# Finer-grained startup loads, output stores and TensorE waits, with attention and weight-split work moved within the schedule

A Trainium2 kernel in raw Bass, reviewed for correctness before it was run.

## The reference

~~~python
import numpy as np
import jax
import jax.numpy as jnp
def _softmax(x, axis=-1):
    return jax.nn.softmax(x, axis=axis)
def _gelu(x):
    return jax.nn.gelu(x, approximate=True)
def _silu(x):
    return jax.nn.silu(x)
def _sigmoid(x):
    return jax.nn.sigmoid(x)
def _layernorm(x, axis=-1, eps=1e-05):
    m = jnp.mean(x, axis=axis, keepdims=True)
    v = jnp.var(x, axis=axis, keepdims=True)
    return (x - m) / jnp.sqrt(v + eps)
def _scatter_add(tgt, idx, src, axis=0):
    return tgt.at[idx].add(src)
def _segment_sum(src, seg, n):
    return jax.ops.segment_sum(src, seg, n)
kernel_name = 'mk_adj_preln_d1_adj_r2_957e18'
def setup_inputs(seed: int=0):
    np.random.seed(seed)
    _w = jnp.asarray
    def _rec_inputs():
        import jax
        import jax.numpy as jnp
        _gk = jax.random.key(seed)
        x = -0.0002928 + 1 * jax.random.normal(jax.random.fold_in(_gk, 1), (16, 512, 256), jnp.float32)
        _a = jax.random.bernoulli(jax.random.fold_in(_gk, 2), 0.015625, (512, 512))
        _af = _a.astype(jnp.float32)
        adj = _af
        return (x, adj)
    x, adj = _rec_inputs()
    def _L0_gnn_setup():
        import jax, jax.numpy as jnp
        import numpy as np
        B, N, D, H = (4, 1024, 256, 8)
        HD = D // H
        key = jax.random.key(seed)
        ks = jax.random.split(key, 10)
        x = jax.random.normal(ks[0], (B, N, D), dtype=jnp.float32)
        adj = (jax.random.uniform(ks[1], (N, N)) < 0.1).astype(jnp.float32)
        s = 1.0 / np.sqrt(D)
        Wq = jax.random.normal(ks[2], (D, D), dtype=jnp.float32) * s
        Wk = jax.random.normal(ks[3], (D, D), dtype=jnp.float32) * s
        Wv = jax.random.normal(ks[4], (D, D), dtype=jnp.float32) * s
        Wo = jax.random.normal(ks[5], (D, D), dtype=jnp.float32) * s
        bq = jnp.zeros((D,), jnp.float32)
        bk = jnp.zeros((D,), jnp.float32)
        bv = jnp.zeros((D,), jnp.float32)
        bo = jnp.zeros((D,), jnp.float32)
        return {'x': x, 'adj': adj, 'Wq': Wq, 'bq': bq, 'Wk': Wk, 'bk': bk, 'Wv': Wv, 'bv': bv, 'Wo': Wo, 'bo': bo}
    _L0_gnn_all = _L0_gnn_setup()
    _L0_gnn_in = {k: v for k, v in _L0_gnn_all.items() if k in ('Wq', 'bq', 'Wk', 'bk', 'Wv', 'bv', 'Wo', 'bo')}
    del _L0_gnn_all
    return {'x': x, 'adj': adj, 'L0_gnn_Wq': _L0_gnn_in['Wq'], 'L0_gnn_bq': _L0_gnn_in['bq'], 'L0_gnn_Wk': _L0_gnn_in['Wk'], 'L0_gnn_bk': _L0_gnn_in['bk'], 'L0_gnn_Wv': _L0_gnn_in['Wv'], 'L0_gnn_bv': _L0_gnn_in['bv'], 'L0_gnn_Wo': _L0_gnn_in['Wo'], 'L0_gnn_bo': _L0_gnn_in['bo']}
def reference(x, adj, L0_gnn_Wq, L0_gnn_bq, L0_gnn_Wk, L0_gnn_bk, L0_gnn_Wv, L0_gnn_bv, L0_gnn_Wo, L0_gnn_bo):
    import jax
    import jax.numpy as jnp
    def _L0_gnn_ref(x, adj, Wq, bq, Wk, bk, Wv, bv, Wo, bo):
        import jax, jax.numpy as jnp
        import numpy as np
        B, N, D, H = (4, 1024, 256, 8)
        HD = D // H
        b, n, d = x.shape
        q = (x @ Wq + bq).reshape(b, n, H, HD)
        k = (x @ Wk + bk).reshape(b, n, H, HD)
        v = (x @ Wv + bv).reshape(b, n, H, HD)
        scores = jnp.einsum('bqhd,bkhd->bhqk', q, k) / jnp.sqrt(jnp.float32(HD))
        scores = scores + (1.0 - adj)[None, None, :, :] * -1000000000.0
        attn = jax.nn.softmax(scores, axis=-1)
        out = jnp.einsum('bhqk,bkhd->bqhd', attn, v).reshape(b, n, d)
        return out @ Wo + bo
    h = jnp.maximum(_layernorm(x, axis=-1), 0.0)
    x = x + _L0_gnn_ref(h, adj, L0_gnn_Wq, L0_gnn_bq, L0_gnn_Wk, L0_gnn_bk, L0_gnn_Wv, L0_gnn_bv, L0_gnn_Wo, L0_gnn_bo)
    return x
_drawn_inputs = setup_inputs
def setup_inputs(seed=0):
    import zlib
    import numpy as np
    out = dict(_drawn_inputs(seed))
    spreads = {'L0_gnn_bq': (0.0, 0.724),
     'L0_gnn_bk': (0.0, 0.8),
     'L0_gnn_bv': (0.0, 0.1),
     'L0_gnn_bo': (0.0, 0.1)}
    factors = {}
    for name, (base, spread) in spreads.items():
        noise = np.random.default_rng([zlib.crc32(name.encode()), seed]).standard_normal(out[name].shape)
        drawn = base * np.exp(spread * noise) if base else spread * noise
        out[name] = jnp.asarray(drawn.astype(out[name].dtype))
    for name, factor in factors.items():
        out[name] = (out[name] * factor).astype(out[name].dtype)
    return out
~~~

## The kernel before

This version passed the check below.

~~~python
import math
from contextlib import ExitStack
import concourse.bass as bass
from concourse import mybir
HEADS = 8
MASKED = 1e9
EPS = 1e-5
def gnn_attention(nc, x, adj, Wq, bq, Wk, bk, Wv, bv, Wo, bo, out):
    fp32 = mybir.dt.float32
    fp32r = mybir.dt.float32r
    ALU = mybir.AluOpType
    ACT = mybir.ActivationFunctionType
    B, N, D = x.shape
    P = 128
    HD = D // HEADS
    TT = N // P
    DT = D // P
    G = P // HD
    UNITS = HEADS * TT
    GU = G * TT
    SCALE = 1.0 / math.sqrt(HD)
    LAG = 3
    SB = 2
    TB = 3
    STEPS = 6
    SR = 4
    assert N == 512 and D == 256 and UNITS == 32 and GU == 16
    JOB_AT = {0: "cq1b", 1: "ck1a", 2: "ck1b", 5: "cv0a", 6: "cv0b", 7: "cv1a", 8: "cv1b",
              9: "nh0", 11: "nh1", 13: "ps1", 15: "nq0a", 16: "nq0b", 17: "nk0a", 18: "nk0b",
              20: "po0a", 21: "po0b", 22: "po1a", 23: "po1b", 28: "cs0", 31: "nq1a"}
    EARLY = 9
    NEXT = {"p": -1, "c": 0, "n": 1}
    OFFSET = {j[1:3]: NEXT[j[0]] for j in JOB_AT.values() if j[3:] != "a"}
    JOBS = list(OFFSET)
    BANK = {j: i % 2 for i, j in enumerate(JOBS)}
    PV_AT = {4: (1, 0), 10: (1, 1), 12: (1, 2), 14: (1, 3), 24: (0, 0), 25: (0, 1), 26: (0, 2), 30: (0, 3)}
    TAKER = [1 if (u + LAG) % 2 == 0 or u + LAG in (5, 21, 27) else 0 for u in range(UNITS)]
    FIRST = [[TAKER.index(by, g * GU) for g in range(DT)] for by in range(2)]
    x_tiles = x.rearrange("b (t p) d -> b p t d", p=P)
    out_tiles = out.rearrange("b (t p) d -> b p t d", p=P)
    ctx = ExitStack()
    with ctx:
        def sb(name, shape, dt=fp32):
            return ctx.enter_context(nc.sbuf_tensor(name, shape, dt))
        def sem(name):
            return ctx.enter_context(nc.semaphore(name))
        ident = sb("ident", [P, P])
        mask = sb("mask", [P, TT, N])
        w_raw = {w: sb(f"w{w}_raw", [P, DT, D]) for w in "qkvo"}
        w_hi = {w: sb(f"w{w}_hi", [P, DT, D], fp32r) for w in "qkvo"}
        w_lo = {w: sb(f"w{w}_lo", [P, DT, D], fp32r) for w in "qkvo"}
        b_col = {w: sb(f"b{w}_col", [P, DT]) for w in "qk"}
        bv_row = sb("bv_row", [P, D])
        bo_row = sb("bo_row", [P, D])
        x_in = sb("x_in", [P, TT, D])
        stats = sb("stats", [P, TT, 6])
        mean_var = sb("mean_var", [P, TT, 2])
        var_eps = sb("var_eps", [P, TT])
        minus_half = sb("minus_half", [P, TT])
        rs_guess = sb("rs_guess", [P, TT])
        rs_square = sb("rs_square", [P, TT])
        rs_error = sb("rs_error", [P, TT])
        rs_factor = sb("rs_factor", [P, TT])
        rstd = sb("rstd", [P, TT])
        normed = sb("normed", [P, TT, D])
        hT_hi = sb("hT_hi", [P, DT, N], fp32r)
        hT_lo = sb("hT_lo", [P, DT, N], fp32r)
        parts = [sb(f"parts{g}", [P, 4, N], fp32r) for g in range(DT)]
        part_hi = {f"{w}{g}": parts[g][:, i, :] for g in range(DT) for w, i in (("q", 0), ("k", 3))}
        part_lo = {f"{w}{g}": parts[g][:, i, :] for g in range(DT) for w, i in (("q", 1), ("k", 2))}
        stacks = [sb(f"stacks{g}", [P, 2, G, N], fp32r) for g in range(DT)]
        v_sb = [sb(f"v_sb{i}", [P, TT, D]) for i in range(2)]
        scores = sb("scores", [P, SR, N])
        neg_max = sb("neg_max", [P, UNITS])
        probs = sb("probs", [P, SR, N])
        row_sum = sb("row_sum", [P, UNITS])
        row_inv = sb("row_inv", [P, UNITS])
        probsT = [sb(f"probsT{g}", [P, G, TT, N]) for g in range(DT)]
        inv_wide = sb("inv_wide", [P, TT, P])
        inv_spread = sb("inv_spread", [P, N])
        attnT = sb("attnT", [P, N])
        attnT_hi = [sb(f"attnT_hi{g}", [P, N], fp32r) for g in range(DT)]
        attnT_lo = [sb(f"attnT_lo{g}", [P, N], fp32r) for g in range(DT)]
        y = sb("y", [P, TT, D])
        def bank(name):
            return ctx.enter_context(nc.psum_tensor(name, [P, N], fp32))
        ps_scores = [bank(f"ps_scores{i}") for i in range(SB)]
        ps_turn = [bank(f"ps_turn{i}") for i in range(TB)]
        ps_attn = bank("ps_attn")
        ps_job = [bank(f"ps_job{i}") for i in range(2)]
        loaded = {n: sem(f"loaded_{n}") for n in ("Wq", "Wk", "Wv", "Wo", "bqk", "bv", "bo", "adj")}
        ident_ready = sem("ident_ready")
        consts_ready = sem("consts_ready")
        scaled_ready = sem("scaled_ready")
        split_hi_ready = sem("split_hi_ready")
        weights_ready = sem("weights_ready")
        x_loaded = sem("x_loaded")
        res_loaded = sem("res_loaded")
        stats_ready = sem("stats_ready")
        mean_var_ready = sem("mean_var_ready")
        rs_step = sem("rs_step")
        normed_ready = sem("normed_ready")
        res_ready = sem("res_ready")
        job_done = {j: sem(f"job_done_{j}") for j in JOBS}
        job_hi = {j: sem(f"job_hi_{j}") for j in JOBS if j[0] in "qkh"}
        job_taken = {j: sem(f"job_taken_{j}") for j in JOBS}
        stacked = [[sem(f"stacked{g}_{j}") for j in range(G)] for g in range(DT)]
        scores_done = sem("scores_done")
        masked_ready = sem("masked_ready")
        probs_ready = sem("probs_ready")
        turned = sem("turned")
        turn_taken = [sem("turn_taken_dve"), sem("turn_taken_act")]
        inv_ready = [sem(f"inv_ready{g}") for g in range(DT)]
        inv_widened = [sem(f"inv_widened{g}") for g in range(DT)]
        attn_done = [sem(f"attn_done{g}") for g in range(DT)]
        attn_hi_ready = [sem(f"attn_hi_ready{g}") for g in range(DT)]
        attn_split = [sem(f"attn_split{g}") for g in range(DT)]
        attn_ready = [sem(f"attn_ready{g}") for g in range(DT)]
        stored = sem("stored")
        def taken(b, u, by):
            return b * TAKER.count(by) + TAKER[:u].count(by)
        def job_before(b, j):
            at = (b - OFFSET[j]) * len(JOBS) + JOBS.index(j) - 2
            while at > -len(JOBS):
                before = JOBS[at % len(JOBS)]
                its = at // len(JOBS) + OFFSET[before]
                if has(its):
                    return before, its
                at -= 2
            return j, -1
        def wait(eng, s, value):
            if not isinstance(value, int) or value > 0:
                eng.wait_ge(s, value)
        def has(b):
            return 0 <= b < B
        def split_attention(eng, b, g):
            wait(eng, attn_ready[g], b + 1)
            wait(eng, job_done["o1"], b)
            eng.tensor_copy(attnT_hi[g][:, :], attnT[:, :]).then_inc(attn_hi_ready[g], 1)
            wait(eng, attn_hi_ready[g], b + 1)
            eng.tensor_tensor(attnT_lo[g][:, :], attnT[:, :], attnT_hi[g][:, :].bitcast(fp32),
                              ALU.subtract).then_inc(attn_split[g], 1)
        block = ctx.enter_context(nc.Block())
        @block.sync
        def _(sp):
            sp.dma_start(x_in[:, :, :], x_tiles[0]).then_inc(x_loaded, 16)
            def load_weight(w, src):
                sp.dma_start(w_raw[w][:, :, :], src.rearrange("(t p) n -> p t n", p=P)).then_inc(loaded["W" + w], 16)
            load_weight("k", Wk)
            load_weight("q", Wq)
            for w, src in (("q", bq), ("k", bk)):
                sp.dma_start(b_col[w][:, :], src.rearrange("(t p) -> p t", p=P),
                             allow_slow_non_contiguous=True).then_inc(loaded["bqk"], 16)
            sp.dma_start(mask[:, :, :], adj.rearrange("(t p) k -> p t k", p=P)).then_inc(loaded["adj"], 16)
            load_weight("v", Wv)
            sp.dma_start(bv_row[:, :], bv.partition_broadcast(P)).then_inc(loaded["bv"], 16)
            load_weight("o", Wo)
            sp.dma_start(bo_row[:, :], bo.partition_broadcast(P)).then_inc(loaded["bo"], 16)
            def stack_up(b, g):
                wait(sp, scores_done, (b - 1) * UNITS + (g + 1) * GU)
                wait(sp, job_taken[f"q{g}"], b + 1)
                wait(sp, job_taken[f"k{g}"], b + 1)
                for j in range(G):
                    for r, (a, z, step) in enumerate(((0, 4, 3), (0, 3, 2), (1, 4, 2), (1, 3, 1))):
                        sp.dma_start(stacks[g][r * HD:(r + 1) * HD, :, j, :].bitcast(fp32),
                                     parts[g][j * HD:(j + 1) * HD, a:z:step, :].bitcast(fp32)).then_inc(stacked[g][j], 16)
            def load_x(b):
                wait(sp, normed_ready, b * TT)
                sp.dma_start(x_in[:, :, :], x_tiles[b]).then_inc(x_loaded, 16)
            def load_residual(b):
                wait(sp, stored, 16 * b)
                sp.dma_start(y[:, :, :], x_tiles[b]).then_inc(res_loaded, 16)
            def store(b):
                wait(sp, job_taken["o0"], b + 1)
                wait(sp, job_taken["o1"], b + 1)
                sp.dma_start(out_tiles[b], y[:, :, :]).then_inc(stored, 16)
            for b in range(-1, B + 1):
                if has(b - 1):
                    load_residual(b - 1)
                if has(b):
                    stack_up(b, 1)
                if has(b + 2):
                    load_x(b + 2)
                if has(b + 1):
                    stack_up(b + 1, 0)
                if has(b - 1):
                    store(b - 1)
            sp.wait_ge(stored, 16 * B)
        @block.gpsimd
        def _(pool):
            pool.memset(ident[:, :], 0.0).then_inc(ident_ready, 1)
            pool.wait_ge(ident_ready, 1)
            pool.affine_select(out=ident[:, :], in_=ident[:, :], compare_op=ALU.not_equal, fill=1.0,
                               base=0, pattern=[[-1, P]], channel_multiplier=1).then_inc(ident_ready, 1)
            pool.memset(minus_half[:, :], -0.5).then_inc(consts_ready, 1)
            pool.wait_ge(consts_ready, 1)
            def inverse_deviation(b):
                done = b * STEPS
                wait(pool, mean_var_ready, (b + 1) * TT)
                pool.tensor_scalar(var_eps[:, :], mean_var[:, :, 1], EPS, None, ALU.add).then_inc(rs_step, 1)
                wait(pool, rs_step, done + 1)
                pool.tensor_tensor(rs_guess[:, :], var_eps[:, :], minus_half[:, :], ALU.pow).then_inc(rs_step, 1)
                wait(pool, rs_step, done + 2)
                pool.tensor_tensor(rs_square[:, :], rs_guess[:, :], rs_guess[:, :], ALU.mult).then_inc(rs_step, 1)
                wait(pool, rs_step, done + 3)
                pool.tensor_tensor(rs_error[:, :], rs_square[:, :], var_eps[:, :], ALU.mult).then_inc(rs_step, 1)
                wait(pool, rs_step, done + 4)
                pool.tensor_scalar(rs_factor[:, :], rs_error[:, :], -0.5, 1.5, ALU.mult, ALU.add).then_inc(rs_step, 1)
                wait(pool, rs_step, done + 5)
                pool.tensor_tensor(rstd[:, :], rs_guess[:, :], rs_factor[:, :], ALU.mult).then_inc(rs_step, 1)
            def norm(b):
                wait(pool, rs_step, (b + 1) * STEPS)
                wait(pool, job_done["h1"], b)
                for t in range(TT):
                    pool.tensor_scalar(normed[:, t, :], x_in[:, t, :], mean_var[:, t, 0:1], rstd[:, t:t + 1],
                                       ALU.subtract, ALU.mult).then_inc(normed_ready, 1)
            def residual(b):
                wait(pool, res_loaded, 16 * (b + 1))
                pool.wait_ge(loaded["bo"], 16)
                pool.tensor_tensor(y[:, :, :], y[:, :, :],
                                   bo_row[:, :].unsqueeze(1).to_broadcast([P, TT, D]), ALU.add).then_inc(res_ready, 1)
            def widen(b, g):
                wait(pool, inv_ready[g], b + 1)
                wait(pool, job_done[f"s{1 - g}"], b + g)
                inv = row_inv[:, g * GU:(g + 1) * GU].rearrange("p (i t) -> p t i", t=TT)
                pool.tensor_copy(inv_wide[:, :, :].rearrange("p t (i d) -> p t i d", d=HD),
                                 inv.unsqueeze(3).to_broadcast([P, TT, G, HD])).then_inc(inv_widened[g], 1)
            inverse_deviation(0)
            for b in range(-1, B + 1):
                if has(b - 1):
                    residual(b - 1)
                    widen(b - 1, 1)
                    split_attention(pool, b - 1, 0)
                    if b - 1 < B - 1:
                        split_attention(pool, b - 1, 1)
                if has(b):
                    widen(b, 0)
                if has(b + 2):
                    inverse_deviation(b + 2)
                    norm(b + 2)
        @block.tensor
        def _(pe):
            pe.wait_ge(ident_ready, 2)
            def score(b, u):
                g, j, t = u // GU, u % GU // TT, u % TT
                if t == 0:
                    wait(pe, stacked[g][j], (b + 1) * 16 * G)
                wait(pe, masked_ready, b * UNITS + u + 1 - SB)
                pe.matmul(ps_scores[(b * UNITS + u) % SB][:, :], stacks[g][:, 0, j, t * P:(t + 1) * P], stacks[g][:, 1, j, :],
                          start=True, stop=True).then_inc(scores_done, 1)
            def turn(b, u):
                wait(pe, probs_ready, b * UNITS + u + 1)
                last = (u - TB) % UNITS
                by = TAKER[last]
                wait(pe, turn_taken[by], taken(b if u >= TB else b - 1, last + 1, by))
                for k in range(TT):
                    mm = pe.transpose(ps_turn[(b * UNITS + u) % TB][:, k * P:(k + 1) * P], probs[:, (b * UNITS + u) % SR, k * P:(k + 1) * P],
                                      ident[:, :])
                mm.then_inc(turned, 1)
            def attend(b, g, k):
                if k == 0:
                    for by in range(2):
                        wait(pe, turn_taken[by], taken(b, (g + 1) * GU, by))
                    wait(pe, job_taken["v0"], b + 1)
                    wait(pe, job_taken["v1"], b + 1)
                    wait(pe, attn_ready[1 - g], b + g)
                for j in range(G):
                    h = g * G + j
                    mm = pe.matmul(ps_attn[j * HD:(j + 1) * HD, :], v_sb[b % 2][:, k, h * HD:(h + 1) * HD],
                                   probsT[g][:, j, k, :], start=(k == 0), stop=(k == TT - 1))
                if k == TT - 1:
                    mm.then_inc(attn_done[g], 1)
            def split_products(dst, pairs, first=True, last=True):
                todo = [(a, r) for (ah, al), (rh, rl) in pairs for a, r in ((ah, rh), (ah, rl), (al, rh))]
                for n, (a, r) in enumerate(todo):
                    mm = pe.matmul(dst, a, r, start=(first and n == 0), stop=(last and n == len(todo) - 1))
                return mm
            def job(b, j, halves):
                kind, n = j[0], int(j[1])
                dst = ps_job[BANK[j]]
                if 0 in halves:
                    before, its = job_before(b, j)
                    wait(pe, job_taken[before], its + 1)
                if kind == "h":
                    wait(pe, normed_ready, (b + 1) * TT)
                    for t in range(TT):
                        mm = pe.transpose(dst[:, t * P:(t + 1) * P], normed[:, t, n * P:(n + 1) * P], ident[:, :])
                elif kind in "qk":
                    wait(pe, weights_ready, 2)
                    wait(pe, job_taken["h0"], b + 1)
                    wait(pe, job_taken["h1"], b + 1)
                    cols = slice(n * P, (n + 1) * P)
                    for d in halves:
                        mm = split_products(dst[:, :], [((w_hi[kind][:, d, cols], w_lo[kind][:, d, cols]),
                                                         (hT_hi[:, d, :], hT_lo[:, d, :]))], d == 0, d == DT - 1)
                elif kind == "v":
                    wait(pe, weights_ready, 3)
                    for i in halves:
                        rows = slice((2 * n + i) * P, (2 * n + i + 1) * P)
                        mm = split_products(dst[:, i * D:(i + 1) * D],
                                            [((hT_hi[:, d, rows], hT_lo[:, d, rows]),
                                              (w_hi["v"][:, d, :], w_lo["v"][:, d, :])) for d in range(DT)])
                elif kind == "s":
                    wait(pe, inv_widened[n], b + 1)
                    for t in range(TT):
                        mm = pe.transpose(dst[:, t * P:(t + 1) * P], inv_wide[:, t, :], ident[:, :])
                elif kind == "o":
                    wait(pe, weights_ready, 4)
                    for g in range(DT):
                        wait(pe, attn_split[g], b + 1)
                    for i in halves:
                        rows = slice((2 * n + i) * P, (2 * n + i + 1) * P)
                        mm = split_products(dst[:, i * D:(i + 1) * D],
                                            [((attnT_hi[g][:, rows], attnT_lo[g][:, rows]),
                                              (w_hi["o"][:, g, :], w_lo["o"][:, g, :])) for g in range(DT)])
                if 1 in halves:
                    mm.then_inc(job_done[j], 1)
            def side_work(b, slot):
                if slot in JOB_AT:
                    j, half = JOB_AT[slot][1:3], JOB_AT[slot][3:]
                    its = b + NEXT[JOB_AT[slot][0]]
                    if has(its):
                        job(its, j, {"": (0, 1), "a": (0,), "b": (1,)}[half])
            for b in range(-1, B + 1):
                for slot in range(UNITS):
                    if has(b):
                        score(b, slot)
                    if slot in PV_AT:
                        g, k = PV_AT[slot]
                        if has(b - g):
                            attend(b - g, g, k)
                    its = b if slot >= LAG else b - 1
                    if has(its):
                        turn(its, (slot - LAG) % UNITS)
                    if b != 0 or slot >= EARLY:
                        side_work(b, slot)
                if b == -1:
                    for slot in range(EARLY):
                        side_work(0, slot)
        @block.vector
        def _(dve):
            def masked(b, u):
                wait(dve, scores_done, b * UNITS + u + 1)
                wait(dve, probs_ready, b * UNITS + u - SR + 1)
                dve.tensor_tensor_reduce(scores[:, (b * UNITS + u) % SR, :], ps_scores[(b * UNITS + u) % SB][:, :], mask[:, u % TT, :], 1.0, 3e38,
                                         ALU.add, ALU.min, neg_max[:, u:u + 1]).then_inc(masked_ready, 1)
            def take_turned(b, u):
                g, j, t = u // GU, u % GU // TT, u % TT
                wait(dve, turned, b * UNITS + u + 1)
                if u == FIRST[0][g]:
                    wait(dve, attn_done[g], b)
                dve.tensor_copy(probsT[g][:, j, :, t * P:(t + 1) * P],
                                ps_turn[(b * UNITS + u) % TB][:, :].rearrange("p (k q) -> p k q", q=P)).then_inc(turn_taken[0], 1)
            def low_part(b, j):
                w, g = j[0], int(j[1])
                wait(dve, job_hi[j], b + 1)
                dve.scalar_tensor_tensor(out=part_lo[j], in0=ps_job[BANK[j]][:, :], scalar=b_col[w][:, g:g + 1],
                                         in1=part_hi[j].bitcast(fp32), op0=ALU.add,
                                         op1=ALU.subtract).then_inc(job_taken[j], 1)
            def low_h(b, j):
                d = int(j[1])
                wait(dve, job_hi[j], b + 1)
                dve.scalar_tensor_tensor(out=hT_lo[:, d, :], in0=ps_job[BANK[j]][:, :], scalar=0.0,
                                         in1=hT_hi[:, d, :].bitcast(fp32), op0=ALU.max,
                                         op1=ALU.subtract).then_inc(job_taken[j], 1)
            def take_v(b, j):
                n = int(j[1])
                wait(dve, job_done[j], b + 1)
                wait(dve, attn_done[1], b - 1)
                dve.tensor_tensor(v_sb[b % 2][:, 2 * n:2 * n + 2, :], ps_job[BANK[j]][:, :].rearrange("p (t n) -> p t n", n=D),
                                  bv_row[:, :].unsqueeze(1).to_broadcast([P, 2, D]), ALU.add).then_inc(job_taken[j], 1)
            def invert(b, g):
                wait(dve, probs_ready, b * UNITS + (g + 1) * GU)
                wait(dve, inv_widened[g], b)
                dve.reciprocal(row_inv[:, g * GU:(g + 1) * GU], row_sum[:, g * GU:(g + 1) * GU]).then_inc(inv_ready[g], 1)
            def normalize(b, g):
                wait(dve, attn_done[g], b + 1)
                wait(dve, job_taken[f"s{g}"], b + 1)
                wait(dve, attn_split[1 - g], b + g)
                dve.tensor_tensor(attnT[:, :], ps_attn[:, :], inv_spread[:, :], ALU.mult).then_inc(attn_ready[g], 1)
                if b == B - 1 and g == 1:
                    split_attention(dve, b, g)
            def take_out(b, j):
                n = int(j[1])
                wait(dve, job_done[j], b + 1)
                wait(dve, res_ready, b + 1)
                dve.tensor_tensor(y[:, 2 * n:2 * n + 2, :], ps_job[BANK[j]][:, :].rearrange("p (t n) -> p t n", n=D),
                                  y[:, 2 * n:2 * n + 2, :], ALU.add).then_inc(job_taken[j], 1)
            def moments(b, t):
                if t == 0:
                    wait(dve, x_loaded, (b + 1) * 16)
                    wait(dve, normed_ready, b * TT)
                dve.bn_stats(stats[:, t, :], x_in[:, t, :]).then_inc(stats_ready, 1)
            def aggregate(b, t):
                wait(dve, stats_ready, b * TT + t + 1)
                dve.bn_aggr(mean_var[:, t, :], stats[:, t, :]).then_inc(mean_var_ready, 1)
            SIDE = {0: (normalize, -1, 0), 2: (low_part, 0, "q1"), 4: (low_part, 0, "k1"), 8: (take_v, 0, "v0"),
                    9: (invert, -1, 1), 10: (take_v, 0, "v1"), 12: (low_h, 1, "h0"), 14: (low_h, 1, "h1"),
                    16: (normalize, -1, 1), 18: (low_part, 1, "q0"), 20: (low_part, 1, "k0"),
                    22: (take_out, -1, "o0"), 24: (take_out, -1, "o1"), 25: (invert, 0, 0)}
            MOMENTS = {26: 0, 27: 1, 28: 2, 29: 3}
            def side_work(b, slot):
                if slot in SIDE:
                    step, off, what = SIDE[slot]
                    if has(b + off):
                        step(b + off, what)
            def weight_low(w, n):
                dve.wait_ge(split_hi_ready, n)
                dve.tensor_tensor(w_lo[w][:, :, :], w_raw[w][:, :, :], w_hi[w][:, :, :].bitcast(fp32),
                                  ALU.subtract).then_inc(weights_ready, 1)
            for t in range(TT):
                moments(0, t)
                if t > 0:
                    aggregate(0, t - 1)
            aggregate(0, TT - 1)
            dve.wait_ge(loaded["Wq"], 16)
            dve.tensor_scalar(w_raw["q"][:, :, :], w_raw["q"][:, :, :], -SCALE, None, ALU.mult).then_inc(scaled_ready, 1)
            weight_low("k", 1)
            dve.wait_ge(scaled_ready, 1)
            weight_low("q", 2)
            dve.wait_ge(loaded["bqk"], 32)
            dve.tensor_scalar(b_col["q"][:, :], b_col["q"][:, :], -SCALE, None, ALU.mult).then_inc(scaled_ready, 1)
            dve.wait_ge(rs_step, STEPS)
            for t in range(TT):
                dve.tensor_scalar(normed[:, t, :], x_in[:, t, :], mean_var[:, t, 0:1], rstd[:, t:t + 1],
                                  ALU.subtract, ALU.mult).then_inc(normed_ready, 1)
            dve.wait_ge(loaded["adj"], 16)
            dve.tensor_scalar(mask[:, :, :], mask[:, :, :], 1.0, -MASKED, ALU.subtract, ALU.mult).then_inc(scaled_ready, 1)
            for b in range(-1, B + 1):
                for slot in range(UNITS):
                    if has(b):
                        masked(b, slot)
                    u = (slot - LAG) % UNITS
                    its = b if slot >= LAG else b - 1
                    if has(its) and TAKER[u] == 0:
                        take_turned(its, u)
                    if b != 0 or slot >= EARLY + 3:
                        side_work(b, slot)
                    if slot in MOMENTS and has(b + 2):
                        moments(b + 2, MOMENTS[slot])
                    if slot - 1 in MOMENTS and has(b + 2):
                        aggregate(b + 2, MOMENTS[slot - 1])
                if b == -1:
                    weight_low("v", 3)
                    dve.wait_ge(loaded["bv"], 16)
                    for slot in range(EARLY + 3):
                        side_work(0, slot)
                    weight_low("o", 4)
                    dve.wait_ge(scaled_ready, 3)
        @block.scalar
        def _(act):
            for w in "kqvo":
                act.wait_ge(loaded["W" + w], 16)
                if w == "q":
                    act.wait_ge(scaled_ready, 1)
                act.activation(w_hi[w][:, :, :], w_raw[w][:, :, :], ACT.Copy).then_inc(split_hi_ready, 1)
            act.wait_ge(scaled_ready, 2)
            def exponential(b, u):
                wait(act, masked_ready, b * UNITS + u + 1)
                wait(act, turned, b * UNITS + u - SR + 1)
                if u % GU == 0:
                    wait(act, inv_ready[u // GU], b)
                act.activation(probs[:, (b * UNITS + u) % SR, :], scores[:, (b * UNITS + u) % SR, :], ACT.Exp, bias=neg_max[:, u:u + 1],
                               scale=-1.0, accum_out=row_sum[:, u:u + 1]).then_inc(probs_ready, 1)
            def take_turned(b, u):
                g, j, t = u // GU, u % GU // TT, u % TT
                wait(act, turned, b * UNITS + u + 1)
                if u == FIRST[1][g]:
                    wait(act, attn_done[g], b)
                act.activation(probsT[g][:, j, :, t * P:(t + 1) * P],
                               ps_turn[(b * UNITS + u) % TB][:, :].rearrange("p (k q) -> p k q", q=P),
                               ACT.Copy).then_inc(turn_taken[1], 1)
            def high_part(b, j):
                w, g = j[0], int(j[1])
                wait(act, job_done[j], b + 1)
                for head in range(G):
                    wait(act, stacked[g][head], b * 16 * G)
                act.activation(part_hi[j], ps_job[BANK[j]][:, :], ACT.Identity,
                               bias=b_col[w][:, g:g + 1]).then_inc(job_hi[j], 1)
            def high_h(b, j):
                d = int(j[1])
                wait(act, job_done[j], b + 1)
                wait(act, job_done["v1"], b)
                act.activation(hT_hi[:, d, :], ps_job[BANK[j]][:, :], ACT.Relu).then_inc(job_hi[j], 1)
            def take_spread(b, g):
                j = f"s{g}"
                wait(act, job_done[j], b + 1)
                wait(act, attn_ready[1 - g], b + g)
                act.activation(inv_spread[:, :], ps_job[BANK[j]][:, :], ACT.Copy).then_inc(job_taken[j], 1)
            SIDE = {1: (high_part, 0, "q1"), 3: (high_part, 0, "k1"), 11: (high_h, 1, "h0"),
                    13: (high_h, 1, "h1"), 15: (take_spread, -1, 1), 17: (high_part, 1, "q0"),
                    19: (high_part, 1, "k0"), 29: (take_spread, 0, 0)}
            def side_work(b, slot):
                if slot in SIDE:
                    step, off, what = SIDE[slot]
                    if has(b + off):
                        step(b + off, what)
            for b in range(-1, B + 1):
                for slot in range(UNITS):
                    if has(b):
                        exponential(b, slot)
                    u = (slot - LAG) % UNITS
                    its = b if slot >= LAG else b - 1
                    if has(its) and TAKER[u] == 1:
                        take_turned(its, u)
                    if b != 0 or slot >= EARLY:
                        side_work(b, slot)
                if b == -1:
                    for slot in range(EARLY):
                        side_work(0, slot)
_INS = ['x', 'adj', 'L0_gnn_Wq', 'L0_gnn_bq', 'L0_gnn_Wk', 'L0_gnn_bk', 'L0_gnn_Wv', 'L0_gnn_bv', 'L0_gnn_Wo',
        'L0_gnn_bo']
def kernel(**inputs):
    import numpy as _np
    import concourse.bacc as _bacc
    from concourse import mybir as _mybir
    from concourse.bass_utils import run_bass_kernel_spmd as _run
    nc = _bacc.Bacc("TRN2", target_bir_lowering=False, num_devices=1)
    arrays, args = {}, []
    for name in _INS:
        a = _np.ascontiguousarray(inputs[name])
        arrays[f"in_{name}_dram"] = a
        args.append(nc.dram_tensor(f"in_{name}_dram", a.shape, _mybir.dt.from_np(a.dtype), kind="ExternalInput").ap())
    args.append(nc.dram_tensor("out_0_dram", arrays["in_x_dram"].shape, _mybir.dt.float32, kind="ExternalOutput").ap())
    gnn_attention(nc, *args)
    r = _run(nc, [arrays], core_ids=[0])
    return r.results[0]["out_0_dram"]
~~~

## The change

The change aims to shorten the prologue and tail of the hand-synchronised attention kernel. The first input batch arrives as four tile loads with their own semaphores, so moments start on the first tile, and each output batch is stored in two halves as soon as each half is ready. TensorE waits for normalised tiles and transposed halves one at a time, and runs the probability transpose of a slot before that slot's attention matmuls. The low part of Wo is computed after batch 0, since its first use is in the following trip.

~~~diff
--- before.py
+++ after.py
@@ -94,8 +94,9 @@
         scaled_ready = sem("scaled_ready")
         split_hi_ready = sem("split_hi_ready")
         weights_ready = sem("weights_ready")
         x_loaded = sem("x_loaded")
+        x_first = [sem(f"x_first{t}") for t in range(TT)]
         res_loaded = sem("res_loaded")
         stats_ready = sem("stats_ready")
         mean_var_ready = sem("mean_var_ready")
         rs_step = sem("rs_step")
@@ -142,9 +143,10 @@
                               ALU.subtract).then_inc(attn_split[g], 1)
         block = ctx.enter_context(nc.Block())
         @block.sync
         def _(sp):
-            sp.dma_start(x_in[:, :, :], x_tiles[0]).then_inc(x_loaded, 16)
+            for t in range(TT):
+                sp.dma_start(x_in[:, t, :], x_tiles[0][:, t, :]).then_inc(x_first[t], 16)
             def load_weight(w, src):
                 sp.dma_start(w_raw[w][:, :, :], src.rearrange("(t p) n -> p t n", p=P)).then_inc(loaded["W" + w], 16)
             load_weight("k", Wk)
             load_weight("q", Wq)
@@ -167,14 +169,15 @@
             def load_x(b):
                 wait(sp, normed_ready, b * TT)
                 sp.dma_start(x_in[:, :, :], x_tiles[b]).then_inc(x_loaded, 16)
             def load_residual(b):
-                wait(sp, stored, 16 * b)
+                wait(sp, stored, 32 * b)
                 sp.dma_start(y[:, :, :], x_tiles[b]).then_inc(res_loaded, 16)
             def store(b):
-                wait(sp, job_taken["o0"], b + 1)
-                wait(sp, job_taken["o1"], b + 1)
-                sp.dma_start(out_tiles[b], y[:, :, :]).then_inc(stored, 16)
+                for n in range(2):
+                    wait(sp, job_taken[f"o{n}"], b + 1)
+                    tiles = slice(2 * n, 2 * n + 2)
+                    sp.dma_start(out_tiles[b][:, tiles, :], y[:, tiles, :]).then_inc(stored, 16)
             for b in range(-1, B + 1):
                 if has(b - 1):
                     load_residual(b - 1)
                 if has(b):
@@ -184,9 +187,9 @@
                 if has(b + 1):
                     stack_up(b + 1, 0)
                 if has(b - 1):
                     store(b - 1)
-            sp.wait_ge(stored, 16 * B)
+            sp.wait_ge(stored, 32 * B)
         @block.gpsimd
         def _(pool):
             pool.memset(ident[:, :], 0.0).then_inc(ident_ready, 1)
             pool.wait_ge(ident_ready, 1)
@@ -281,17 +284,16 @@
                 if 0 in halves:
                     before, its = job_before(b, j)
                     wait(pe, job_taken[before], its + 1)
                 if kind == "h":
-                    wait(pe, normed_ready, (b + 1) * TT)
                     for t in range(TT):
+                        wait(pe, normed_ready, b * TT + t + 1)
                         mm = pe.transpose(dst[:, t * P:(t + 1) * P], normed[:, t, n * P:(n + 1) * P], ident[:, :])
                 elif kind in "qk":
                     wait(pe, weights_ready, 2)
-                    wait(pe, job_taken["h0"], b + 1)
-                    wait(pe, job_taken["h1"], b + 1)
                     cols = slice(n * P, (n + 1) * P)
                     for d in halves:
+                        wait(pe, job_taken[f"h{d}"], b + 1)
                         mm = split_products(dst[:, :], [((w_hi[kind][:, d, cols], w_lo[kind][:, d, cols]),
                                                          (hT_hi[:, d, :], hT_lo[:, d, :]))], d == 0, d == DT - 1)
                 elif kind == "v":
                     wait(pe, weights_ready, 3)
@@ -315,8 +317,12 @@
                                               (w_hi["o"][:, g, :], w_lo["o"][:, g, :])) for g in range(DT)])
                 if 1 in halves:
                     mm.then_inc(job_done[j], 1)
             def side_work(b, slot):
+                if slot in PV_AT:
+                    g, k = PV_AT[slot]
+                    if has(b - g):
+                        attend(b - g, g, k)
                 if slot in JOB_AT:
                     j, half = JOB_AT[slot][1:3], JOB_AT[slot][3:]
                     its = b + NEXT[JOB_AT[slot][0]]
                     if has(its):
@@ -324,12 +330,8 @@
             for b in range(-1, B + 1):
                 for slot in range(UNITS):
                     if has(b):
                         score(b, slot)
-                    if slot in PV_AT:
-                        g, k = PV_AT[slot]
-                        if has(b - g):
-                            attend(b - g, g, k)
                     its = b if slot >= LAG else b - 1
                     if has(its):
                         turn(its, (slot - LAG) % UNITS)
                     if b != 0 or slot >= EARLY:
@@ -386,10 +388,12 @@
                 wait(dve, res_ready, b + 1)
                 dve.tensor_tensor(y[:, 2 * n:2 * n + 2, :], ps_job[BANK[j]][:, :].rearrange("p (t n) -> p t n", n=D),
                                   y[:, 2 * n:2 * n + 2, :], ALU.add).then_inc(job_taken[j], 1)
             def moments(b, t):
-                if t == 0:
-                    wait(dve, x_loaded, (b + 1) * 16)
+                if b == 0:
+                    dve.wait_ge(x_first[t], 16)
+                elif t == 0:
+                    wait(dve, x_loaded, b * 16)
                     wait(dve, normed_ready, b * TT)
                 dve.bn_stats(stats[:, t, :], x_in[:, t, :]).then_inc(stats_ready, 1)
             def aggregate(b, t):
                 wait(dve, stats_ready, b * TT + t + 1)
@@ -444,10 +448,11 @@
                     weight_low("v", 3)
                     dve.wait_ge(loaded["bv"], 16)
                     for slot in range(EARLY + 3):
                         side_work(0, slot)
+                    dve.wait_ge(scaled_ready, 3)
+                if b == 0:
                     weight_low("o", 4)
-                    dve.wait_ge(scaled_ready, 3)
         @block.scalar
         def _(act):
             for w in "kqvo":
                 act.wait_ge(loaded["W" + w], 16)
~~~

## The check

The check is the build for the chip, then a run in the instruction-level simulator with its race detector on. The run must end, and the outputs must be finite and agree with the reference within bounds. The ways it can end:

A. it passes
B. a data race: two accesses to the same memory (SBUF, PSUM or DRAM) that nothing orders, a PSUM bank conflict among them
C. a semaphore race: a wait that different increments can meet, or an increment or clear that is not ordered with a wait and can change what the wait sees
D. deadlock or hang: instructions wait on each other for ever, whether the build finds the cycle, the simulator stops, or the run times out
E. NaN or inf turns up in an output or on the way
F. wrong values: finite, but they differ from the reference by more than the check allows
G. a read of memory that was never written or still holds another tile's data, or an access out of bounds
H. the build refuses the kernel: no space, an operand or instruction that the hardware rules do not allow, or a check of the builder such as low-precision accumulation
I. the chip stops the program with an error

## The review, before the run

**x_in and its semaphores.** Batch 0 now arrives through four DMAs into disjoint slices `x_in[:, t, :]`, each counted by its own `x_first[t]`. `moments(0, t)` waits for 16 on exactly that semaphore.
- `x_loaded` now starts with `load_x(1)`, so batch b is complete at 16·b. The new wait is `x_loaded, b * 16`, which gives 16 for b=1 and 240 for b=15.
- `load_x(1)` overwrites x_in after `normed_ready >= 4`. DVE raises that after waiting for all four `x_first`, so both write-after-write and write-after-read are ordered.

**y, out and `stored`.** Each batch adds 2·16. `load_residual(b)` waits for 32·b and the tail waits for 32·16 = 512.
- No wait uses a half total, and `store(b)` is issued only after the earlier total has been seen, so another batch's increments cannot meet a wait.
- Store half 0 reads `y[:, 0:2, :]` after `job_taken["o0"]`, while DVE may still be updating `y[:, 2:4, :]`. The bytes are disjoint, and so are the two output row ranges.
- Pool's residual add precedes both halves, because `take_out` waits for `res_ready`.

**normed.** The `h` job waits for `normed_ready >= b*TT + t + 1` before transposing tile t.
- Increments 1 to 4 come from DVE in order; later ones come from Pool in order.
- `norm(b)` waits for `job_done["h1"] >= b`, so Pool cannot produce increment 5 until TensorE has consumed 4. The same holds for every later batch, and with the increments in order each intermediate count names one tile.

**hT and the q/k jobs.** Half d waits only for `job_taken[f"h{d}"]` and reads only `hT_hi[:, d, :]` and `hT_lo[:, d, :]`. That token follows both the ACT write (through `job_hi`) and the DVE write.
- The v jobs have no h wait of their own. They follow `q0b` and `k1b` on TensorE, both of which waited for h1.
- Bank ownership still goes through `job_before`. For example, q0 is in bank 1 behind h1 of the same batch, and k0 is in bank 0 behind s1, or behind h0 for batches 0 and 1.

**Attention moved after the transpose.** This has the most ways to deadlock and deserves the least trust.
- At slot 4, `turn(b, 1)` needs `probs_ready` for u=1 and the taker of u=30 of batch b-1. Neither depends on `attend(b-1, 1, 0)`.
- At slot 14, turn u=11 needs the take of u=8, at DVE/ACT slot 11. DVE blocks on `attn_done[1]` only at slot 16 in `normalize`.
- At slots 24 to 30, turns 21 to 27 need takes 18 to 24. The g=1 takes need `attn_done[1] >= b`, issued at slot 14.
- At slot 30, turn 27 precedes the last g=0 matmul. DVE first waits for that matmul at slot 0 of the next trip.
- The turn never relied on the attention waits: its own `turn_taken` count covers the ps_turn bank three turns back.
- Attention now sits inside `side_work`, which is skipped for b=0 below slot 9. The only such slot is 4 with g=1, where `has(-1)` is false. The prologue call `side_work(0, 4)` is empty for the same reason. Trip B still runs `attend(B-1, 1, k)`.

**weight_low("o", 4).** It now runs at the end of DVE trip 0. Increments stay in the order k, q, v, o, so `weights_ready` values 2, 3 and 4 keep their meaning.
- The first o job is at trip 1, slot 20, so DVE needs nothing from it before publishing 4.
- `split_hi_ready` reaches 4 in the ACT prologue.
- `dve.wait_ge(scaled_ready, 3)` still precedes `masked(0, 0)`, so the mask read stays ordered.

**Remaining checks.** Slices match in shape ([128, 256] and [128, 2, 256]). Four more semaphores bring the kernel's own total to 85, against the 256 per core stated in the Trainium skill's overview page, of which some are reserved. No SBUF or PSUM allocation changes. The arithmetic and accumulation order are untouched, so numerics and initialisation match the passing version.

Chances: A 0.91, B 0.03, C 0.015, D 0.025, E 0.002, F 0.006, G 0.004, H 0.006, I 0.002.

Forecast: A.

## The result

The version passed the check.

## Which parts matter

Each of these was run through the same check:

- the change without its part at lines 146 to 176 (from `sp.dma_start(x_in[:, :, :], x_tiles[0]).then_inc(x_loaded, 16)`) of the kernel before: deadlocked ("DeadlockException: Deadlock detected! / simulate(): machine quiescent with 46 timeline(s) still parked — deadlock: /   core 0 I-11368: parked on SemWait { wait: SyncWait { sync_type: semaphore, id: 110, ant_name: Some("scaled_ready"), wait_mode: sem_ge_imm, wait_value: Some(1), wait_reg: None }, receive_overhead_ns: 8 }")
- the change without its part at lines 188 to 287 (from `sp.wait_ge(stored, 16 * B)`) of the kernel before: failed with a semaphore race ("SemaphoreRace: The program ends on core 0 but no engine of the core is ordered after these semaphore increments. Wait for each on core 0 before the program ends (a plain Pool drain also waits for Pool's own DMAs): /   semaphore $180 stored: SP (I-793) (incremented it to 496), SP (I-795) (incremented it to 512)")
- the change without its part at lines 390 to 449 (from `if t == 0:`) of the kernel before: deadlocked ("DeadlockException: Deadlock detected! / simulate(): machine quiescent with 46 timeline(s) still parked — deadlock: /   core 0 I-11384: parked on SemWait { wait: SyncWait { sync_type: semaphore, id: 110, ant_name: Some("scaled_ready"), wait_mode: sem_ge_imm, wait_value: Some(1), wait_reg: None }, receive_overhead_ns: 8 }")

## Why

**First load and its counter.** `x_first[t]` is raised by one DMA each and read by one wait each, `dve.wait_ge(x_first[t], 16)`. `x_loaded` loses its batch-0 increment, so batch b stands at 16·b, and the wait becomes `wait(dve, x_loaded, b * 16)`. The two halves of this edit must go together, and two runs show it.
- With the load left as before, nothing raises `x_first`. DVE's first instruction in code order, `moments(0, 0)`, waits for it. The scaling of Wq that first raises `scaled_ready` stands later in DVE's stream, so ACT's `act.wait_ge(scaled_ready, 1)` never ends. That agrees with the one parked wait the tool printed.
- With the DVE side left as before, `moments(0, 0)` waits for `x_loaded` at 16. The first increment now belongs to `load_x(1)` on SP, after `wait(sp, normed_ready, b * TT)`, which is 4. DVE would raise those four only after the moments. DVE and SP wait on each other, and ACT again parks on `scaled_ready`.

**Reuse of x_in.** `load_x(1)` overwrites x_in once `normed_ready` is 4. DVE reaches that only after waiting for all four `x_first`, so the old writes and reads are both ordered.

**The halves of the store.** Each batch adds 32 to `stored`, and sixteen batches add 512. `load_residual(b)` waits for 32·b, at most 480 for b=15. The tail waits for `32 * B`. With the tail left at `16 * B`, the tool named exactly the increments to 496 and 512, the last batch's two stores, as followed by no engine. That confirms the count and shows the tail wait is needed. The DMA page of the Trainium skill warns that two DMAs in flight on one semaphore can mix their partial increments. Here no wait on `stored` asks for half a batch, and SP issues the next batch's stores after `load_residual` has waited for that total, so the total implies both landed. A wait on a half-batch total would be such a slip (not run).

**y between the halves.** The first store may read `y[:, 0:2, :]` while DVE writes `y[:, 2:4, :]` for `o1`. The slices are disjoint, and each store waits for its own `job_taken`.

**Per-tile waits on normed.** `wait(pe, normed_ready, b * TT + t + 1)` names one tile because the increments come in order, first DVE's four and then Pool's, and Pool's `norm(b)` first waits for `job_done["h1"]` at b before it overwrites `normed`. Because of that wait, increment 5 cannot come before TensorE has used the first four.

**Per-half waits on hT.** Half d reads only `hT_hi[:, d, :]` and `hT_lo[:, d, :]`. The v jobs carry no h wait of their own; they stand after `q1`'s and `k1`'s second halves on TensorE, which waited for `h1`.

**Attention after the turn.** In slot 4 of trip b, `turn(b, 1)` needs the take of u=30 of batch b-1, which DVE does in slot 1. In slot 14, `turn(b, 11)` needs the take of u=8, which DVE does in slot 11. DVE's first stop for the `attn_done[1]` of batch b-1 is in slot 16, so no turn of slots 4 to 14 waits behind a DVE step that waits for the attention issued after it. In slots 24 to 30 the turns need takes done by slot 27, and DVE first waits for that attention in slot 0 of the next trip.

**Low part of Wo.** It follows DVE's trip 0. TensorE's first o job is in trip 1, slot 20, and everything DVE needs from TensorE before it comes from earlier TensorE work. The wait for `scaled_ready` at 3 stays ahead of `masked(0, 0)`.

**Not settled.** No printed run leaves out the attention move or the per-half q/k waits. The first run's line range also covers the residual wait and the store, the second's seems to cover the per-tile wait too, and the third's covers the Wo move, but their failures come from the counters, so they do not test those pieces alone. What the 46 parked timelines are is not shown either.

## On a chip

No chip run is shown, so whether the finer loads and stores save time there is open. The DMA page of the Trainium skill gives each transfer a roughly fixed cost of about 2 µs, and each load of batch 0's x is now 128 KiB instead of one load of 512 KiB; the sizes follow from the shapes in the code.

## The review in hindsight

The forecast was right. The deciding steps were the recounts: "`x_loaded` now starts with `load_x(1)`, so batch b is complete at 16·b" and "Each batch adds 2·16", with the tail at 512. The runs with parts left out failed at exactly these couplings, and the tool printed 496 and 512 as the last two increments.

The place given least trust, the attention move, was closed by slot counts that hold, though no run isolates it. Its "only at slot 16" is too strong: DVE's `take_turned` for u=16 also waits for `attn_done[1]` at slot 19, and `take_v` waits for an earlier count of it, which changes nothing in the conclusion.

One count is wrong: "Four more semaphores bring the kernel's own total to 85". Counting the declarations gives 8 in `loaded`, 16 up to `res_ready` with `x_first` included, 12 + 6 + 12 for jobs, 8 in `stacked`, 4 + 2 for scores and turns, 12 in the inverse and attention pairs, and 1 for `stored`: 81. The conclusion is unaffected.

## What to carry to other kernels

When one DMA is split into several, recount every wait on its semaphore, including the one that ends the program: here an old tail value left the last two increments unwaited and was refused as a semaphore race. When the first trip moves to a semaphore of its own, the old counter shifts for all later trips, and changing only the producer or only the consumer deadlocked. Where transfers in flight share one semaphore, check that no wait asks for less than the total of all that may be in flight by then, unless the later ones are issued only after the counted total has been waited for.
